# A change to a kernel

A Trainium2 kernel in Tile. Each change is traced through the code before it is run; then its result is given, and at the end why.

## The inputs

From the reference program:

~~~python
kernel_name = 'mk_gps_d1_gnn_r8_59c911'
~~~

The reference program's inputs, by name, type and shape:

~~~text
x: float32 [1250, 768]
src: int32 [21250]
dst: int32 [21250]
L0_gnn_norm_g: float32 [768]
L0_gnn_norm_b: float32 [768]
L0_gnn_W1: float32 [768, 768]
L0_gnn_a_src1: float32 [4, 192]
L0_gnn_a_dst1: float32 [4, 192]
L0_gnn_b1: float32 [768]
L0_gnn_W2: float32 [768, 192]
L0_gnn_a_src2: float32 [2, 96]
L0_gnn_a_dst2: float32 [2, 96]
L0_gnn_b2: float32 [192]
L0_gnn_Wu: float32 [960, 768]
L0_gnn_bu: float32 [768]
L0_mix_kqv_w: float32 [2304, 768]
L0_mix_kqv_b: float32 [2304]
L0_mix_proj_w: float32 [768, 768]
L0_mix_proj_b: float32 [768]
L0_mix_w: float32 [12, 32, 64]
L0_ffn_router_w: float32 [8, 768]
L0_ffn_w1: float32 [8, 256, 768]
L0_ffn_w2: float32 [8, 768, 256]
~~~

## The kernel

This version passes the check below. Parts that the changes do not touch are left out, as marked.

~~~python
from contextlib import ExitStack
import concourse.bass as bass
import concourse.tile as tile
from concourse import mybir
from concourse.masks import make_identity
from concourse._compat import with_exitstack
from concourse.bass_types import dram_disjoint_views
F32 = mybir.dt.float32
BF16 = mybir.dt.bfloat16
I32 = mybir.dt.int32
I16 = mybir.dt.int16
AF = mybir.ActivationFunctionType
ALU = mybir.AluOpType
AX = mybir.AxisListType
PSUM = bass.MemoryType.PSUM
N = 1250
D = 768
P = 125
NT = N // P
# ... lines 20 to 23 left out
NE, FI = 8, 256
NQ = NE + (2 * (P * NT // 2 - P) + P * NT + NE * (P - 1)) // P
DX = D + 2
NQ1 = (2 * N + NE * P // 2) // P
# ... lines 28 to 33 left out
NCH = NEDGE // P
# ... lines 35 to 39 left out
HW = HALF + 1
# ... lines 41 to 46 left out
GW = 198
HC = 196
CH = C1 // 2
# ... lines 50 to 59 left out
):
# ... lines 61 to 99 left out
    resp = ctx.enter_context(tc.tile_pool(name="resp", bufs=1))
    acc = resp.tile([P, NT, H1 * GW], F32, name="acc")
# ... lines 102 to 115 left out
    def transposed(psum, in_tile, cols, emit, tag, rows=P, bufs=None):
        for b0 in range(0, len(cols), 4):
            n = min(4, len(cols) - b0)
            pt = psum.tile([128, 4, P], F32, tag="tr", name=f"tr_{tag}_{b0}", bufs=bufs)
# ... lines 120 to 199 left out
    for name in ("dst", "src"):
        e_f = edc.tile([P, NCH], F32, name=f"{name}_f")
        edges[name] = e_f
        for c0, n in ((0, 128), (128, NCH - 128)):
            e_r = wgc.tile([128, P], F32, tag="er", name=f"er_{name}_{c0}", bufs=1)
            nc.vector.tensor_copy(e_r[:n, :], e_is[name, c0][:n, :])
            pt = ps.tile([P, 128], F32, tag="tr", name=f"pt_{name}_{c0}")
# ... lines 207 to 223 left out
    nc.vector.tensor_scalar(hi, edges["dst"], float(P), None, op0=ALU.subtract)
    nc.vector.tensor_tensor(off[:, 1, : NCH - SLACK], hi[:, : NCH - SLACK], mid[:, SLACK:], ALU.is_ge)
    nc.vector.tensor_reduce(bad[:, NT : NT + 1], off.rearrange("p a c -> p (a c)"), AX.X, ALU.max)
    def with_loops(rows, t):
        own = rows[:, t * P : (t + 1) * P]
        nc.vector.tensor_tensor(own, own, identb, ALU.add)
    def masked(pool, rows, t, bufs=None):
# ... lines 231 to 237 left out
    def adjacency():
        pe, due = {}, []
        first = {t: min(c for c in range(NCH) if t in tiles_of(c)) for t in range(NT)}
        last = {t: max(c for c in range(NCH) if t in tiles_of(c)) for t in range(NT)}
# ... lines 242 to 254 left out
        def turned_counts(t, cf):
            with_loops(cf, t)
            masked(adp, cf, t, bufs=1)
            for u0 in range(0, NT, 4):
                n = min(4, NT - u0)
                pt = ps.tile([128, 4, P], F32, tag="tr", name=f"ct_{t}_{u0}")
# ... lines 261 to 264 left out
        def later(c, fn, *args):
            due.append((c, fn, args))
        def chain(t, c):
            pi = counted(t)
            def second():
                cf = parted(t, pi)
                later(c + 7, turned_counts, t, cf)
            later(c + 3, second)
        for c in range(NCH):
# ... lines 274 to 286 left out
            for i, t in enumerate(tl):
                if c == first[t]:
                    pe[t] = ps.tile([P, 512], F32, tag="pe", name=f"pe_{t}")
                nc.tensor.matmul(
                    pe[t][:, : TH + 1], oh_d[:, i * P : (i + 1) * P], oh_s, start=(c == first[t]), stop=(c == last[t])
                )
                if c == last[t]:
                    later(c + 1, chain, t, c + 1)
            yield
        while due:
            due.sort(key=lambda d: d[0])
            d = due.pop(0)
            d[1](*d[2])
    steps = adjacency()
    def adj(n=NCH):
        for _ in range(n):
            if next(steps, 0) == 0:
# ... lines 304 to 306 left out
    for h in range(H2):
        for i in range(2):
            pr = wg.tile([CH, 2 * H1, C2], F32, tag="wT", name=f"pr_{h}_{i}", bufs=3)
            nc.vector.tensor_tensor(
                pr, R[:, :, h * (C2 + 1) : h * (C2 + 1) + C2],
                a2[:, i, h * C2 : (h + 1) * C2].unsqueeze(1).to_broadcast([CH, 2 * H1, C2]), ALU.mult,
            )
            nc.vector.tensor_reduce(R[:, :, score_col[h][i] : score_col[h][i] + 1], pr, AX.X, ALU.add)
# ... lines 315 to 322 left out
    for h in range(H1):
        wT = []
        for j in range(2):
            wT.append(wg.tile([CH, D], F32, tag="wT", name=f"wT_{h}_{j}", bufs=3))
            q0 = (2 * h + j) * CH
            for b0, n in ((0, 4), (4, 2)):
                pt = ps.tile([128, 4, 128], F32, tag="tr", name=f"w1t_{h}_{j}_{b0}")
                for i in range(n):
                    nc.tensor.transpose(pt[:CH, i, :], w1_sb[:, b0 + i, q0 : q0 + CH], ident)
# ... lines 332 to 342 left out
        for i, cb in enumerate((c1b, c0b)):
            pc = ps.tile([P, GW], F32, tag="ac", name=f"pc_{h}_{i}")
            for j in range(2):
                nc.tensor.matmul(
                    pc, vv[:, 2 * h + j, i : i + 1].to_broadcast([CH, P]), R[:, 2 * h + j, :],
# ... lines 348 to 351 left out
    for q in range(2 * H1):
        nc.tensor.matmul(
            pc2, b1T[:, q : q + 1].to_broadcast([CH, P]), R[:, q, :HC], start=(q == 0), stop=(q == 2 * H1 - 1)
# ... lines 355 to 360 left out
    def normalised(g):
        t0, t1 = g * GT, (g + 1) * GT
        for t in range(t0, t1):
            stats_of(ln, acc[:, t, :D], mv1[:, t, :], f"a{t}")
        rs1 = rstd_of(ln, mv1, "a", t0, t1)
        for t in range(t0, t1):
            xn = acc[:, t, :D]
            nc.vector.tensor_scalar(
                xn, xn, mv1[:, t, 0:1], rs1[:, t - t0 : t - t0 + 1], op0=ALU.subtract, op1=ALU.mult
            )
    def by_features(g):
        for t in range(g * GT, (g + 1) * GT):
            def keep_xn(b0, n, pt, t=t):
                nc.scalar.copy(xnT[:, b0 : b0 + n, t * P : (t + 1) * P], pt[:, :n, :])
            transposed(ps, acc[:, t, :D], BLOCKS, keep_xn, f"xn{t}")
    def spread(pool, psum, v, n, dram, r0, name):
        pt = psum.tile([128, 128], F32, tag="tr", name=f"pt_{name}")
# ... lines 378 to 388 left out
    def bounds(pool, psum, s, mx, heads, row0, name):
# ... lines 390 to 393 left out
        nc.vector.tensor_tensor(ab[:, :, 0, :], s[:, :, 1, :], mt, ALU.subtract)
        nc.vector.scalar_tensor_tensor(ab[:, :, 1, :], s[:, :, 1, :], SLOPE, mt, op0=ALU.mult, op1=ALU.subtract)
        spread(pool, psum, ab.rearrange("p h a t -> p (h a t)"), heads * 2 * NT, ab_d, row0, f"ab_{name}")
    def projected(pool, w_sb, part, g, tag, pump):
        pT = pool.tile([128, KD, GN], F32, tag="pT", name=f"pT_{tag}_{g}", bufs=1)
        sT = pool.tile([128, KD, GN], F32, tag="sT", name=f"sT_{tag}_{g}", bufs=1)
        for f0 in range(0, KD, 2):
            pk = pump.psum.tile([128, 2, GN], F32, tag="pk", name=f"pk_{tag}_{g}_{f0}")
# ... lines 402 to 415 left out
    class Pump:
        def __init__(self, psum, fn=lambda: None):
            self.psum, self.fn = psum, fn
# ... lines 419 to 421 left out
    with tc.tile_pool(name="kpp", bufs=1) as kpp:
# ... lines 423 to 433 left out
        for t in range(NT):
            stats_of(ln, acc[:, t, :D], mv2[:, t, :], f"b{t}")
# ... lines 436 to 438 left out
        for g in range(NG):
            kT, k2T = projected(kt, wk_sb, 0, g, "k", Pump(ps, lambda: adj(6)))
            for tt in range(GT):
# ... lines 442 to 448 left out
                nc.scalar.activation(kp, pkp.rearrange("p f m -> p (f m)"), AF.Exp)
# ... lines 450 to 455 left out
        nc.vector.tensor_reduce(nbad, pb, AX.X, ALU.add)
# ... lines 457 to 462 left out
        for t0, n in ((0, 4), (4, 4), (8, 2)):
            pst = ps.tile([2 * H1, 4 * P], F32, tag="tr", name=f"pst_{t0}")
# ... lines 465 to 476 left out
        def score_of(cb):
            return cb.rearrange("p (h c) -> p h c", c=GW)[:, :, HC : HC + 2].unsqueeze(3).to_broadcast(four)
        def of_tokens(v):
            return v.unsqueeze(1).unsqueeze(1).to_broadcast(four)
# ... lines 481 to 489 left out
        def maxima():
            for h0 in range(0, H1, 2):
                rows1 = rwp.tile([P, 2, N], F32, tag="rows", name=f"rows1_{h0}")
                for i in range(2):
                    nc.sync.dma_start(out=rows1[:, i, :], in_=to_all(sr_d, (h0 + i) * N, [[1, N]]))
                for t in range(NT):
                    nm = rwp.tile([P, N], BF16, tag="nm", name=f"nmr_{h0}_{t}", bufs=2)
                    nc.sync.dma_start(out=nm, in_=nm_d[t])
                    for i in range(2):
                        greatest(rwp, nm, rows1[:, i, :], mx1[:, h0 + i, t : t + 1], f"{t}_{h0 + i}")
                        yield
# ... lines 501 to 508 left out
        for r in range(3):
            pt = ps.tile([128, 128], F32, tag="tr", name=f"pks_{r}")
# ... lines 511 to 513 left out
        for k in range(KD):
            pS = ps.tile([128, NF], F32, tag="ac", name=f"pS_{k}")
            for t in range(NT):
                nc.tensor.matmul(pS, acc[:, t, k * 128 : (k + 1) * 128], kps[t], start=(t == 0), stop=(t == NT - 1))
            nc.scalar.copy(sT_[:, k, :], pS)
            for _ in range(4 if k >= 2 else 0):
                next(mxs, 0)
# ... lines 521 to 537 left out
    for t in range(NT):
        tmp = gt_.tile([P, H1 * GW], F32, tag="tmp", name=f"tmp_{t}")
        nc.vector.scalar_tensor_tensor(tmp, c1b, am2[:, t : t + 1], c0b, op0=ALU.mult, op1=ALU.add)
        for hf in range(2):
# ... lines 542 to 547 left out
            nc.vector.scalar_tensor_tensor(
                acc[:, t, cs], pg, rs2[:, t : t + 1], tmp[:, cs], op0=ALU.mult, op1=ALU.add
            )
            for _ in range(2 if hf else 1):
                next(mxs, 0)
        av = acc[:, t, :].rearrange("p (h c) -> p h c", c=GW)
        nc.gpsimd.memset(av[:, :, HC : HC + 1], 1.0)
    for _ in mxs:
        pass
    order_.__exit__(None, None, None)
    closed(gtp_, w12p_)
    def projected_values(psum, pj_sb):
        for r in range(3):
            for hf in range(2):
                pm = psum.tile([128, 384], F32, tag="ac", name=f"pm_{r}_{hf}")
# ... lines 563 to 569 left out
    def query(pool, psum, g, pump):
        qT, q2T = projected(pool, wq_sb, 1, g, "q", pump)
        for r in range(3):
            gs = slice(g * GN, (g + 1) * GN)
            pq = psum.tile([128, GN], F32, tag="ac", name=f"pq_{g}_{r}")
# ... lines 575 to 578 left out
            nc.scalar.activation(qpn[:, r, gs], pq, AF.Exp)
            pd = psum.tile([128, GN], F32, tag="ac", name=f"pd_{g}_{r}")
# ... lines 581 to 583 left out
            nc.vector.reciprocal(den, den)
# ... lines 585 to 591 left out
    with tc.If(flag > 0):
        with tc.tile_pool(name="gd", bufs=1) as gd, tc.tile_pool(name="ps_g", bufs=1, space=PSUM) as ps_g:
            for own, other in (("dst", "src"), ("src", "dst")):
                up = gd.tile([P, NCH], F32, tag="up", name=f"g_up_{own}")
                nc.vector.tensor_scalar(up, edges[other], float(HALF), None, op0=ALU.is_ge)
                gmod = gd.tile([P, NCH], F32, tag="gmod", name=f"g_mod_{own}")
                nc.vector.scalar_tensor_tensor(gmod, up, -float(HALF), edges[other], op0=ALU.mult, op1=ALU.add)
                gw = gd.tile([P, NCH], F32, tag="gw", name=f"g_wgt_{own}")
                nc.vector.tensor_scalar(gw, up, float(GBASE - 1), 1.0, op0=ALU.mult, op1=ALU.add)
                for tiles in PASSES:
                    nt = len(tiles)
                    sums = gd.tile([P, 2, 2, HW], F32, tag="acc", name=f"acc_{own}_{tiles[0]}")
                    nc.gpsimd.memset(sums[:, :nt], 0.0)
                    c = 0
                    for gi, size in enumerate(GROUPS):
                        pg = [
                            ps_g.tile([P, 2, 512], F32, tag=f"pg{i}", name=f"pg_{own}_{tiles[i]}_{gi}")
                            for i in range(nt)
                        ]
                        for j in range(size):
                            gs = gd.tile([P, HW], BF16, tag="gs", name=f"gs_{own}_{tiles[0]}_{c}", bufs=2)
# ... lines 613 to 615 left out
                            gt = gd.tile([P, 2 * P], BF16, tag="gt", name=f"gt_{own}_{tiles[0]}_{c}", bufs=2)
                            nc.vector.tensor_scalar(
                                gt[:, : nt * P], iota[:, tiles[0] * P : (tiles[0] + nt) * P],
                                edges[own][:, c : c + 1], None, op0=ALU.is_equal,
# ... lines 620 to 627 left out
                        for i in range(nt):
                            pi = gd.tile([P, HW], I32, tag="gpi", name=f"gpi_{own}_{tiles[i]}_{gi}")
                            nc.scalar.copy(pi.rearrange("p (a c) -> p a c", a=2), pg[i][:, :, :HB])
                            two = gd.tile([P, 2, HW], I32, tag="two", name=f"two_{own}_{tiles[i]}_{gi}")
                            nc.vector.tensor_scalar(two[:, 0, :], pi, GBASE - 1, None, op0=ALU.bitwise_and)
                            nc.vector.tensor_scalar(two[:, 1, :], pi, 12, None, op0=ALU.logical_shift_right)
                            nc.vector.tensor_tensor(sums[:, i], sums[:, i], two, ALU.add)
                    for i, t in enumerate(tiles):
                        full = gd.tile([P, N], F32, tag="full", name=f"full_{own}_{t}")
                        nc.vector.tensor_copy(full.rearrange("p (a c) -> p a c", a=2), sums[:, i, :, :HALF])
                        with_loops(full, t)
                        if own == "src":
# ... lines 640 to 650 left out
    TH_ = NT // 2
    HN = TH_ * P
    pa_, ps_pa = opened(name="ps_pa", bufs=1, space=PSUM)
    def attend(pool, s, sx, rowt, h, u, hf, hv, cw, pas, tag):
        e1 = pool.tile([P, HN], F32, tag="e1", name=f"e1_{tag}_{h}_{hf}_{u}", bufs=2)
        nc.scalar.activation(e1, rowt[:, 0, :], AF.Exp, bias=s[:, h, 0, u : u + 1])
        e2 = pool.tile([P, HN], F32, tag="e2", name=f"e2_{tag}_{h}_{hf}_{u}", bufs=2)
        nc.scalar.activation(e2, rowt[:, 1, :], AF.Exp, bias=sx[:, h, u : u + 1])
# ... lines 659 to 665 left out
    def row_tile(pool, h0, h, hf, tag):
        rowt = pool.tile([P, 2, HN], F32, tag="rowt", name=f"rowt_{tag}_{h}_{hf}", bufs=2)
        nc.sync.dma_start(out=rowt, in_=to_all(ab_d, ((h0 + h) * 2) * N + hf * HN, [[N, 2], [1, HN]]))
# ... lines 669 to 673 left out
    def first_layer():
        for h in range(H1):
            for hf in range(2):
                rowt = row_tile(gap, 0, h, hf, "a")
                pas = [ps_pa.tile([P, 256], F32, tag=f"pa{i}", name=f"pa_a_{h}_{hf}_{i}") for i in range(TH_)]
                for u in range(NT):
                    attend(gap, s1, s1x, rowt, h, u, hf, acc[:, u, h * GW : h * GW + HC + 1], HC + 1, pas, "a")
                    yield
                for i in range(TH_):
                    t = hf * TH_ + i
                    rden = gap.tile([P, 1], F32, tag="rden", name=f"rden_a_{h}_{t}", bufs=2)
                    nc.vector.reciprocal(rden, pas[i][:, HC : HC + 1])
# ... lines 686 to 688 left out
    q1_, q1 = opened(name="q1", bufs=1)
    fl = first_layer()
    for g in range(NG):
        query(q1, ps_b, g, Pump(ps_b, lambda: [next(fl, 0) for _ in range(2)]))
    pj_sb = weight(mw, proj_wT, "pj_sb", nc.sync)
    for _ in range(8):
        next(fl, 0)
    projected_values(ps_b, pj_sb)
    wu_sb = weight(mw, Wu[0:D, :], "wu_sb", nc.sync)
    for _ in fl:
        pass
# ... lines 700 to 718 left out
    psc_, ps_c = opened(name="ps_c", bufs=1, space=PSUM)
    def updates():
        for t in range(NT):
# ... lines 722 to 724 left out
            po = ps_c.tile([P, 2, 512], F32, tag="po", name=f"po_{t}")
            ts = slice(t * P, (t + 1) * P)
            for hf in range(2):
# ... lines 728 to 732 left out
                yield
            nc.scalar.copy(acc[:, t, :D].rearrange("p (a c) -> p a c", a=2), po[:, :, :384])
            nc.gpsimd.tensor_tensor(acc[:, t, :D], acc[:, t, :D], xr, ALU.add)
# ... lines 736 to 745 left out
    with tc.manual_schedule(engines={ET.PE, ET.Activation}):
        for _ in range(9):
            next(ups, 0)
        bounds(g2m, ps_c, s2, mx2, H2, H1 * 2 * NT, "g2")
        for _ in range(3):
            next(ups, 0)
    pcs = ps_c.tile([P, NE], F32, tag="tr", name="pcs")
# ... lines 753 to 764 left out
    def second_layer(h, hf):
        rowt = row_tile(gap, H1, h, hf, "b")
        pas = [ps_pa.tile([P, 256], F32, tag=f"pa{i}", name=f"pa_b_{h}_{hf}_{i}") for i in range(TH_)]
        for u in range(NT):
            attend(gap, s2, s2x, rowt, h, u, hf, h2[:, u, h * (C2 + 1) : (h + 1) * (C2 + 1)], C2 + 1, pas, "b")
            yield
        for i in range(TH_):
# ... lines 772 to 775 left out
            nc.vector.reciprocal(rden, pas[i][:, C2 : C2 + 1])
            nc.vector.tensor_scalar(o2s[t][:, h * C2 : (h + 1) * C2], pas[i][:, :C2], rden, None, op0=ALU.mult)
    oTs = {}
    def out_turned(psum, t, bufs=None):
# ... lines 780 to 783 left out
        transposed(psum, o2s[t], [(0, C2), (C2, C2)], keep_o2, f"o2{t}", bufs=bufs)
        oTs[t] = oT
    def updated(psum, t):
        oT = oTs.pop(t)
        po = psum.tile([P, 2, 512], F32, tag="po", name=f"po2_{t}", bufs=1)
# ... lines 789 to 794 left out
        xa = acc[:, t, :D].rearrange("p (a c) -> p a c", a=2)
        nc.vector.tensor_tensor(xa, po[:, :, :384], xa, ALU.add)
        stats_of(g2p, acc[:, t, :D], mv3[:, t, :], f"c{t}")
    x2Ts = {}
    def update_turned(psum, t, bufs=None):
# ... lines 800 to 802 left out
        transposed(psum, acc[:, t, :D], BLOCKS, keep_xm, f"xm{t}", bufs=bufs)
        x2Ts[t] = xT
    def logits(pl, t):
        xT = x2Ts.pop(t)
        for k in range(KD):
            nc.tensor.matmul(pl, xT[:, k, :], rw[:, k, :], start=(k == 0), stop=(k == KD - 1))
    rs3s = {}
    def stored(hf):
        t0, t1 = hf * TH_, (hf + 1) * TH_
        rs3 = rs3s[hf] = rstd_of(small, mv3, "c", t0, t1)
        nc.vector.tensor_copy(acc[:, t0:t1, D : D + 1], mv3[:, t0:t1, 0:1])
        nc.vector.tensor_copy(acc[:, t0:t1, D + 1 : DX], rs3.unsqueeze(2))
        for t in range(t0, t1):
            nc.sync.dma_start(out=x2_t[:, t, :], in_=acc[:, t, :DX])
            if not hf:
                nc.sync.dma_start(out=xh_t[:, t, :], in_=acc[:, t, :DX])
    for h in range(H2):
        for u, _ in enumerate(second_layer(h, 0)):
            if u % 5 in (1, 3):
                next(ups, 0)
    for _ in ups:
        pass
    closed(oup_, qpp_, mw_, mop_, xnp_)
    rtc = ctx.enter_context(tc.tile_pool(name="rtc", bufs=1))
    ew1p = ctx.enter_context(tc.tile_pool(name="ew1p", bufs=1))
    ew1 = ew1p.tile([128, NE, KD, FI], F32, name="ew1")
    for e_ in range(NE):
        nc.sync.dma_start(out=ew1[:, e_], in_=w1T[e_].rearrange("(k p) i -> p k i", p=128))
    share = rtc.tile([P, NQ], F32, name="share")
    take = rtc.tile([P, 3, NQ], I32, name="take")
    whose = rtc.tile([P, NQ], I32, name="whose")
    used = rtc.tile([1, 1], I32, name="used")
# ... lines 835 to 840 left out
    places = rtc.tile([P, NQ], F32, name="places")
    nc.gpsimd.iota(places, pattern=[[1, NQ]], base=0, channel_multiplier=0, allow_small_or_imprecise_dtypes=True)
# ... lines 843 to 846 left out
    nc.vector.tensor_tensor(low_i[:, 0, :], ids_i, low_i[:, 1, :], ALU.subtract)
# ... lines 848 to 851 left out
    before = rtc.tile([P, NE, NE], F32, name="before")
    nc.gpsimd.memset(before, 0.0)
    for i in range(1, NE):
        nc.gpsimd.memset(before[:, i, 0:i], 1.0)
    lg = rtc.tile([P, NT, NE], F32, name="lg")
    rank = rtc.tile([P, NT, NE], F32, name="rank")
    sel = rtc.tile([P, NT, NE], F32, name="sel")
    pick = rtc.tile([P, NT, 2, NE], F32, name="pick")
    pos = rtc.tile([P, NT, NE], F32, name="pos")
# ... lines 861 to 872 stand in the diff
        for b in bufs:
            nc.gpsimd.memset(b[:, :pad, :], 0.0)
        nc.gpsimd.memset(bufs[0][:, pad : pad + 1, :], start)
        src_v = v if len(v.shape) > 2 else v.unsqueeze(2)
        nc.vector.tensor_copy(bufs[0][:, pad + 1 :, :], src_v[:, : n - 1, :])
        step, cur = 1, 0
        while step < n:
            a, b = bufs[cur], bufs[1 - cur]
            nc.vector.tensor_tensor(b[:, pad:, :], a[:, pad:, :], a[:, pad - step : pad + n - step, :], ALU.add)
            step, cur = 2 * step, 1 - cur
        return bufs[cur][:, pad:, :]
    def picked(i, hs, v, of):
        n = hs.stop - hs.start
        each2 = rtc.tile([P, NT, 2, NE], F32, tag="each2", name=f"each2_{i}_{hs.start}")
        nc.vector.tensor_tensor(each2[:, :n], of[:, hs], v, ALU.mult)
# ... lines 888 to 906 stand in the diff
        nc.vector.tensor_scalar(sel[:, hs], rank[:, hs], 2.0, None, op0=ALU.is_lt)
        yield
        pcum = psum.tile([P, 2, TH_, NE], F32, tag="rt" if hf else "tr", name=f"pcum_{hf}", bufs=1)
        nc.tensor.matmul(pcum[:, 0], upper, sel[:, hs], start=True, stop=True)
        nc.tensor.matmul(pcum[:, 1], ones[:P, :P], sel[:, hs], start=True, stop=True)
        for k in range(2):
# ... lines 913 to 919 stand in the diff
        if hf:
            nc.vector.tensor_tensor(cum, cum, first.unsqueeze(1).to_broadcast(three), ALU.add)
        nc.vector.tensor_tensor(loads[hf], cum[:, TH_ - 1, :], tot[:, TH_ - 1, :], ALU.add)
        nc.vector.tensor_tensor(pos[:, hs], pcum[:, 0], cum, ALU.add)
        picked(0, hs, pos[:, hs].unsqueeze(2).to_broadcast([P, TH_, 2, NE]), pick)
        over2 = rtc.tile([P, TH_ * 2, NT - 1], F32, tag="over2", name=f"over2_{hf}")
        nc.vector.tensor_tensor(
            over2, at[:, 0, hs].rearrange("p t k -> p (t k)").unsqueeze(2).to_broadcast([P, TH_ * 2, NT - 1]),
            tens[:, 1:].unsqueeze(1).to_broadcast([P, TH_ * 2, NT - 1]), ALU.is_ge,
        )
        nc.vector.tensor_reduce(nth[:, hs].rearrange("p t k -> p (t k)"), over2, AX.X, ALU.add)
        nc.vector.scalar_tensor_tensor(r_[:, hs], nth[:, hs], -float(P), at[:, 0, hs], op0=ALU.mult, op1=ALU.add)
    def rows_of(hf):
        hs = slice(hf * TH_, (hf + 1) * TH_)
        nc.vector.tensor_tensor(
            oh_r[:, hf * NT : (hf + 1) * NT, :],
            r_[:, hs].rearrange("p t k -> p (t k)").unsqueeze(2).to_broadcast([P, NT, P]),
            col.unsqueeze(1).to_broadcast([P, NT, P]), ALU.is_equal,
        )
    def first_tiles(psum):
        h0, two0 = slice(0, TH_), [P, TH_, 2, NE]
        nc.vector.tensor_scalar(first, loads[0], float(P), None, op0=ALU.max)
        m0 = rtc.tile([P, TH_, 2], F32, name="m0")
        nc.vector.tensor_scalar(m0, nth[:, h0], 1.0, None, op0=ALU.is_lt)
        pick0 = rtc.tile(two0, F32, name="pick0")
        nc.vector.tensor_tensor(pick0, pick[:, h0], m0.unsqueeze(3).to_broadcast(two0), ALU.mult)
        what0 = rtc.tile([P, TH_ * 2, 2, NE], BF16, name="what0")
        for i in range(2):
            nc.vector.tensor_tensor(
# ... lines 949 to 962 stand in the diff
            out_turned(ps_c, t)
            updated(ps_c, t)
            yield
        stored(0)
        for t in range(TH_):
            update_turned(ps_c, t)
            yield
            pl = ps_c.tile([P, NE], F32, tag="tr", name=f"plg_{t}")
            logits(pl, t)
            nc.scalar.copy(lraw[:, t, :], pl)
# ... lines 973 to 979 stand in the diff
            next(fh, 0)
# ... lines 981 to 994 stand in the diff
        )
# ... lines 996 to 1002 stand in the diff
            nc.scalar.activation(xm, xg[:, :D], AF.Identity, bias=nb, scale=xg[:, D + 1 : DX])
        else:
            nc.vector.tensor_scalar(
                xm, xg[:, :D], xg[:, D : D + 1], xg[:, D + 1 : DX], op0=ALU.subtract, op1=ALU.mult
            )
        xms[q] = xm
    def turned(q):
        xT = exa.tile([128, KD, P], F32, tag="xTe", name=f"xTe_{q}")
        def keep_x(b0, n, pt):
# ... lines 1012 to 1018 stand in the diff
            e_r = nc.values_load(
                whose[0:1, q : q + 1], engines=[mybir.EngineType.PE], min_val=0, max_val=NE - 1,
                skip_runtime_bounds_check_because="a count of experts, at most NE - 1 by the min above",
            )
            whose_r[q] = bass.ds(e_r, 1)
        xT = xts.pop(q)
        ph = ps_x.tile([P, FI], F32, tag="ph", name=f"ph_{q}", bufs=2)
        for k in range(KD):
            nc.tensor.matmul(
# ... lines 1028 to 1037 stand in the diff
        def keep_h(b0, n, pt):
            if q < NE:
                nc.scalar.copy(hT, pt[:, :n, :])
            else:
# ... lines 1042 to 1075 stand in the diff
    ntl = rtc.tile([P, NE], F32, name="ntl")
    q_ = rtc.tile([P, NT, 2], F32, name="q_")
    slot = rtc.tile([P, NT, 2], F32, name="slot")
    later = rtc.tile([P, NT, 2], F32, name="later")
    end = rtc.tile([P, NE], F32, name="end")
# ... lines 1081 to 1089 stand in the diff
        nc.vector.tensor_tensor(
            dst.rearrange("p (t k) q -> p t k q", k=2), oh, v.unsqueeze(3).to_broadcast(list(oh.shape)), ALU.mult
# ... lines 1092 to 1098 stand in the diff
        plist = ps_x.tile([P, 2, w], F32, tag="rt", name=f"plist_{q0}")
        for i in range(NT * 2):
            nc.tensor.matmul(plist, oh_r[:, i, :], what[:, i], start=(i == 0), stop=(i == NT * 2 - 1))
        nc.vector.tensor_copy(list_i[:, :, q0:q1], plist)
        nc.vector.tensor_tensor(take[:, 0, q0:q1], list_i[:, 0, q0:q1], list_i[:, 1, q0:q1], ALU.add)
        big_e = [P, w, NE]
        past = rtc.tile(big_e, F32, tag="past", name=f"past_{q0}")
        nc.vector.tensor_tensor(
            past, places[:, q0:q1].unsqueeze(2).to_broadcast(big_e), end.unsqueeze(1).to_broadcast(big_e), ALU.is_gt
        )
# ... lines 1109 to 1131 stand in the diff
        nc.vector.tensor_tensor(share[:, q0:q1], share[:, q0:q1], lists[:, 0, :], ALU.add)
        goal = rtc.tile([P, 2, w], F32, tag="goal", name=f"goal_{q0}")
        nc.vector.scalar_tensor_tensor(
            goal[:, 0, :], lists[:, 4, :], float(P), lists[:, 5, :], op0=ALU.mult, op1=ALU.add
        )
        nc.vector.tensor_tensor(goal[:, 1, :], list_i[:, 0, q0:q1], list_i[:, 1, q0:q1], ALU.add)
        nc.vector.scalar_tensor_tensor(
            goal, goal, -BIG, lists[:, 3:4, :].to_broadcast([P, 2, w]), op0=ALU.add, op1=ALU.mult
        )
        nc.vector.tensor_scalar(take[:, 1:3, q0:q1], goal, BIG, None, op0=ALU.add)
    def routed():
# ... lines 1143 to 1155 stand in the diff
        nc.vector.tensor_tensor(
            over, loads[1].unsqueeze(2).to_broadcast([P, NE, NT - 1]),
            tens[:, 1:].unsqueeze(1).to_broadcast([P, NE, NT - 1]), ALU.is_gt,
        )
        nc.vector.tensor_reduce(ntl, over, AX.X, ALU.add)
        beg = scan(ntl, NE, 4, "beg", float(NE - 1))
# ... lines 1162 to 1199 stand in the diff
        picked(2, slice(0, NT), comb.unsqueeze(2).to_broadcast(two), pick)
        rest = at[:, 2]
        for i in range(3):
            nc.vector.tensor_copy(parts[i], rest)
            if i < 2:
                nxt = rtc.tile([P, NT, 2], F32, name=f"rest_{i}")
# ... lines 1206 to 1212 stand in the diff
        po = ps_x.tile([P, 2, 512], F32, tag="po", name=f"po3_{q}")
        for hf in range(2):
            for c in range(2):
                nc.tensor.matmul(
                    po[:, hf, :384], hT[:, c, :],
                    ew2[:, e_r, c, hf * 384 : (hf + 1) * 384].rearrange("p o n -> p (o n)"),
                    start=(c == 0), stop=(c == 1),
                )
        y = exb.tile([P, D], F32, tag="y", name=f"y_{q}", bufs=3)
        nc.scalar.activation(
            y.rearrange("p (a c) -> p a c", a=2), po[:, :, :384], AF.Copy, scale=share[:, q : q + 1]
        )
        if keep:
            nc.sync.dma_start(out=y_d[q * P : (q + 1) * P, :], in_=y)
        kept[q] = y
        nc.vector.tensor_tensor(xg[:, :D], xg[:, :D], y, ALU.add)
        sums[q] = xg[:, :D]
    def fetch_half(q):
        if q > 0:
            nc.gpsimd.indirect_dma_start(
                out=halves[:, q % BEHIND, :], out_offset=None, in_=y_d[0 : q * P, :],
                in_offset=bass.IndirectOffsetOnAxis(ap=take[:, 1, q : q + 1], axis=0),
                bounds_check=q * P - 1, oob_is_err=False,
            )
    def hand_out(q):
        fin = sums.pop(q)
        if q > 0:
            nc.vector.tensor_tensor(fin, fin, halves[:, q % BEHIND, :], ALU.add)
        return nc.gpsimd.indirect_dma_start(
            out=outs[q][:, :], out_offset=bass.IndirectOffsetOnAxis(ap=take[:, 2, q : q + 1], axis=0),
            in_=fin, in_offset=None, bounds_check=N - 1, oob_is_err=False,
# ... lines 1244 to 1302 stand in the diff
            asked += 1
        if asked < NQ1 and asked - given < BEHIND:
            continue
        final = hand_out(given)
        given += 1
    manual_.__exit__(None, None, None)
    with tc.issue_after(final.ins):
# ... lines 1310 to 1326 stand in the diff
            hand_out(q)
def kernel(**inputs):
    import numpy as np
    import concourse.bacc as bacc
    from concourse.bass_utils import run_bass_kernel_spmd
    a = {k.removeprefix("L0_gnn_"): np.asarray(v) for k, v in inputs.items()}
    kqv_b = a["L0_mix_kqv_b"]
    laid = {
# ... lines 1335 to 1361 left out
    for name, v in laid.items():
        v = np.ascontiguousarray(v)
        arrays[f"in_{name}"] = v
        args.append(nc.dram_tensor(f"in_{name}", v.shape, mybir.dt.from_np(v.dtype), kind="ExternalInput").ap())
    args.append(nc.dram_tensor("out_0", (N, D), F32, kind="ExternalOutput").ap())
# ... lines 1367 to 1370 left out
~~~

## The check

Each version is built for the chip and then run in the instruction-level simulator with its race detector on. The run must end, and the outputs must be finite and agree with the reference within bounds. A version can fail by a data race, a semaphore race, a deadlock, NaN or inf, wrong values, a read of memory that it has not written, or a refusal by the build. The simulator fills memory that was never written with NaN and refuses most reads of bytes that still belong to an earlier tile. Tile gives a tile its slot at its first write; tiles of one tag take their slots in the order in which the code first writes them, while other ready work may be reordered; a deadlock over slots is found when the kernel is built.

## Change 1, to the kernel above

~~~diff
--- before.py
+++ after.py
@@ -861,12 +861,18 @@
     at = rtc.tile([P, 3, NT, 2], F32, name="at")
     nth = rtc.tile([P, NT, 2], F32, name="nth")
     r_ = rtc.tile([P, NT, 2], F32, name="r_")
-    oh_r = rtc.tile([P, NT * 2, P], BF16, name="oh_r")
+    big = rtc.tile([P, 5 * DX], F32, name="big")
+    def carved(o, a, b, c=None):
+        v = big.bitcast(BF16)[:, o : o + a * b * (c or 1)]
+        return v.rearrange("p (a b) -> p a b", a=a) if c is None else v.rearrange("p (a b c) -> p a b c", a=a, b=b)
+    oh_r = carved(0, NT * 2, P)
     pickb = rtc.tile([P, NT, 2, NE], F32, name="pickb")
     nthq = rtc.tile([P, NT, 2], F32, name="nthq")
     first = rtc.tile([P, NE], F32, name="first")
     list_i = rtc.tile([P, 2, NQ], F32, name="list_i")
     loads = [rtc.tile([P, NE], F32, name=f"load_{i}") for i in range(2)]
+    red = rtc.tile([P, 4, NT], F32, name="red")
+    prob = rtc.tile([P, NT, NE], F32, name="prob")
     def scan(v, n, pad, name, start=0.0):
         w = v.shape[2] if len(v.shape) > 2 else 1
         bufs = [rtc.tile([P, pad + n, w], F32, tag=f"{name[:3]}{i}", name=f"{name}_{i}") for i in range(2)]
@@ -888,19 +894,22 @@
         nc.vector.tensor_reduce(at[:, i, hs, :], each2[:, :n], AX.X, ALU.add)
     def placed(psum, hf, pl):
         hs = slice(hf * TH_, (hf + 1) * TH_)
-        three, big = [P, TH_, NE], [P, TH_, NE, NE]
+        three, big8 = [P, TH_, NE], [P, TH_, NE, NE]
         off = rtc.tile(three, F32, tag="off", name=f"off_{hf}")
         nc.vector.tensor_tensor(
             off, mv3[:, hs, 0:1].to_broadcast(three), csum.unsqueeze(1).to_broadcast(three), ALU.mult
         )
         nc.vector.tensor_tensor(off, pl, off, ALU.subtract)
         nc.vector.tensor_tensor(lg[:, hs], off, rs3s[hf].unsqueeze(2).to_broadcast(three), ALU.mult)
-        cmp = rtc.tile(big, F32, tag="cmp", name=f"cmp_{hf}")
-        eq = rtc.tile(big, F32, tag="eq", name=f"eq_{hf}")
-        others = lg[:, hs].unsqueeze(2).to_broadcast(big)
-        own = lg[:, hs].unsqueeze(3).to_broadcast(big)
+        if hf:
+            nc.vector.tensor_reduce(red[:, 0, :], lg, AX.X, ALU.max)
+            nc.vector.tensor_tensor(prob, lg, red[:, 0, :].unsqueeze(2).to_broadcast([P, NT, NE]), ALU.subtract)
+            nc.scalar.activation(prob, prob, AF.Exp)
+        cmp, eq = (big[:, 3010 + 320 * i : 3330 + 320 * i].rearrange("p (t a b) -> p t a b", t=TH_, a=NE) for i in range(2))
+        others = lg[:, hs].unsqueeze(2).to_broadcast(big8)
+        own = lg[:, hs].unsqueeze(3).to_broadcast(big8)
         nc.vector.tensor_tensor(eq, others, own, ALU.is_equal)
-        nc.vector.tensor_tensor(eq, eq, before.unsqueeze(1).to_broadcast(big), ALU.mult)
+        nc.vector.tensor_tensor(eq, eq, before.unsqueeze(1).to_broadcast(big8), ALU.mult)
         nc.vector.tensor_tensor(cmp, others, own, ALU.is_gt)
         nc.vector.tensor_tensor(cmp, cmp, eq, ALU.add)
         nc.vector.tensor_reduce(rank[:, hs], cmp, AX.X, ALU.add)
@@ -913,7 +922,6 @@
             nc.vector.tensor_scalar(pick[:, hs, k, :], rank[:, hs], float(k), None, op0=ALU.is_equal)
         if hf:
             nc.scalar.copy(pickb[:, hs], pick[:, hs])
-            yield
         tot = rtc.tile(three, F32, tag="tot", name=f"tot_{hf}")
         nc.vector.tensor_copy(tot, pcum[:, 1])
         cum = scan(tot, TH_, 4, f"cum_{hf}")
@@ -949,14 +957,15 @@
                 what0[:, :, i, :].rearrange("p (t k) e -> p t k e", k=2), pick0,
                 ids[:, i, h0].unsqueeze(2).unsqueeze(3).to_broadcast(two0), ALU.mult,
             )
-        plist = psum.tile([P, 2, NE], F32, tag="tr", name="plist_0")
+        nc.vector.tensor_tensor(pickb[:, h0], pick[:, h0], pick0, ALU.subtract)
+        picked(1, h0, places[:, :NE].unsqueeze(1).unsqueeze(1).to_broadcast(two0), pick0)
+        nc.vector.tensor_tensor(nthq[:, h0], nth[:, h0], at[:, 1, h0], ALU.add)
+        yield
+        plist = psum.tile([P, 2, NE], F32, tag="tr", name="plist_0", bufs=3)
         for i in range(TH_ * 2):
             nc.tensor.matmul(plist, oh_r[:, i, :], what0[:, i], start=(i == 0), stop=(i == TH_ * 2 - 1))
         nc.vector.tensor_copy(list_i[:, :, :NE], plist)
         nc.vector.tensor_tensor(take[:, 0, :NE], list_i[:, 0, :NE], list_i[:, 1, :NE], ALU.add)
-        nc.vector.tensor_tensor(pickb[:, h0], pick[:, h0], pick0, ALU.subtract)
-        picked(1, h0, places[:, :NE].unsqueeze(1).unsqueeze(1).to_broadcast(two0), pick0)
-        nc.vector.tensor_tensor(nthq[:, h0], nth[:, h0], at[:, 1, h0], ALU.add)
     lraw = rtc.tile([P, TH_, NE], F32, name="lraw")
     def first_half():
         for t in range(TH_):
@@ -973,7 +982,6 @@
         for _ in placed(ps_c, 0, lraw):
             pass
         rows_of(0)
-        first_tiles(ps_c)
     fh = first_half()
     for h in range(H2):
         for _ in second_layer(h, 1):
@@ -981,14 +989,17 @@
     for _ in fh:
         pass
     closed(gap_, pa_, psc_)
-    AHEAD, BEHIND, LAG = 4, 3, 7
+    AHEAD, BEHIND, LAG = 6, 3, 6
     exa = ctx.enter_context(tc.tile_pool(name="exa", bufs=2))
     ps_x = ctx.enter_context(tc.tile_pool(name="ps_x", bufs=1, space=PSUM))
-    whose_r, xgs, xms, xts, hws, hts, sums, kept = {}, {}, {}, {}, {}, {}, {}, {}
+    whose_r, xgs, xms, xts, phs, hws, hts, sums, kept = {}, {}, {}, {}, {}, {}, {}, {}, {}
     outs = dram_disjoint_views(out, NQ)
-    room = [acc[:, t, :DX] for t in range(NT)]
-    def gather(q):
-        xg = room[q % len(room)]
+    spare = exa.tile([P, 3, DX], F32, name="spare", bufs=1)
+    room = [acc[:, t, :DX] for t in range(TH_)] + [spare[:, i, :] for i in range(3)]
+    room += [acc[:, t, :DX] for t in range(TH_, NT)] + [big[:, i * DX : (i + 1) * DX] for i in range(5)]
+    assert len(room) == 18
+    def gather(q, xg=None):
+        xg = room[q % len(room)] if xg is None else xg
         nc.gpsimd.indirect_dma_start(
             out=xg, out_offset=None, in_=xh_d[:, :] if q < NE else x2_d[:, :],
             in_offset=bass.IndirectOffsetOnAxis(ap=take[:, 0, q : q + 1], axis=0),
@@ -996,7 +1007,7 @@
         xgs[q] = xg
     def normed(q):
         xg = xgs[q]
-        xm = exa.tile([P, D], F32, tag="xm", name=f"xme_{q}")
+        xm = exa.tile([P, D], F32, tag="xm", name=f"xme_{q}", bufs=1)
         if q < NE:
             nb = exa.tile([P, 1], F32, tag="nb", name=f"nb_{q}")
             nc.vector.scalar_tensor_tensor(nb, xg[:, D : D + 1], -1.0, xg[:, D + 1 : DX], op0=ALU.mult, op1=ALU.mult)
@@ -1012,7 +1023,7 @@
             nc.scalar.copy(xT[:, b0 : b0 + n, :], pt[:, :n, :])
         transposed(ps_x, xms.pop(q), BLOCKS, keep_x, f"xe{q}", bufs=3)
         xts[q] = xT
-    def hidden(q):
+    def products(q):
         if q < NE:
             whose_r[q] = slice(q, q + 1)
         else:
@@ -1028,10 +1039,12 @@
                 ph, xT[:, k, :], ew1[:, whose_r[q], k, :].rearrange("p o i -> p (o i)"),
                 start=(k == 0), stop=(k == KD - 1),
             )
-        sg = exa.tile([P, FI], F32, tag="sg", name=f"sg_{q}", bufs=1)
-        nc.scalar.activation(sg, ph, AF.Sigmoid)
+        phs[q] = ph
+    def gated(q):
+        ph = phs.pop(q)
         hw = exa.tile([P, FI], F32, tag="hw", name=f"hw_{q}")
-        nc.vector.tensor_tensor(hw, sg, ph, ALU.mult)
+        nc.scalar.activation(hw, ph, AF.Sigmoid)
+        nc.vector.tensor_tensor(hw, hw, ph, ALU.mult)
         hws[q] = hw
     def hidden_turned(q):
         hT = exa.tile([128, 2, P], F32, tag="hT", name=f"hT_{q}", bufs=LAG + 1)
@@ -1042,34 +1055,42 @@
                 nc.vector.tensor_copy(hT, pt[:, :n, :])
         transposed(ps_x, hws.pop(q), [(0, 128), (128, 128)], keep_h, f"he{q}", bufs=3)
         hts[q] = hT
-    for q in range(TH_):
-        gather(q)
     manual_ = tc.manual_schedule(engines={ET.PE, ET.DVE, ET.Activation, ET.Pool})
     manual_.__enter__()
     plg = ps_x.tile([P, TH_, NE], F32, tag="rt", name="plg")
+    ft = first_tiles(ps_x)
     for i in range(TH_ + 3):
         if i < TH_:
             out_turned(ps_x, TH_ + i, bufs=3)
+        if i == 0:
+            next(ft)
         if 2 <= i <= TH_ + 1:
             update_turned(ps_x, TH_ + i - 2, bufs=3)
+        if i == TH_ + 1:
+            stored(1)
         if 1 <= i <= TH_:
             updated(ps_x, TH_ + i - 1)
+        if i == 1:
+            for _ in ft:
+                pass
+            for q in range(NE):
+                gather(q)
         if i >= 3:
             logits(plg[:, i - 3, :], TH_ + i - 3)
         if i == TH_:
-            stored(1)
-            for q in range(TH_, NE):
-                gather(q)
-        if i >= TH_:
-            normed(i - TH_)
+            normed(0)
+        if i == TH_ + 1:
+            turned(0)
+            normed(1)
+        if i == TH_ + 2:
+            turned(1)
+            normed(2)
     closed(g2p_, h2p_, cntp_)
     ew2p = ctx.enter_context(tc.tile_pool(name="ew2p", bufs=1, side="right"))
     ew2 = ew2p.tile([128, NE, 2, D], F32, name="ew2")
     for e_ in range(NE):
         nc.sync.dma_start(out=ew2[:, e_], in_=w2T[e_].rearrange("(c p) n -> p c n", p=128))
     exb = ctx.enter_context(tc.tile_pool(name="exb", bufs=1))
-    more_room = exb.tile([P, 3, DX], F32, name="more_room")
-    room += [more_room[:, i, :] for i in range(3)]
     halves = exb.tile([P, BEHIND, D], F32, name="halves")
     nc.gpsimd.memset(halves, 0.0)
     over = rtc.tile([P, NE, NT - 1], F32, name="over")
@@ -1081,9 +1102,9 @@
     parts = [rtc.tile([P, NT, 2], BF16, name=f"part_{i}") for i in range(3)]
     two = [P, NT, 2, NE]
     def told(oh, q0, q1):
-        big_q = [P, NT, 2, q1 - q0]
+        big_q = list(oh.shape)
         nc.vector.tensor_tensor(
-            oh, q_.unsqueeze(3).to_broadcast(big_q),
+            oh, q_[:, : big_q[1]].unsqueeze(3).to_broadcast(big_q),
             places[:, q0:q1].unsqueeze(1).unsqueeze(1).to_broadcast(big_q), ALU.is_equal,
         )
     def listed(dst, oh, v):
@@ -1092,7 +1113,7 @@
         )
     def tokens(oh, q0, q1):
         w = q1 - q0
-        what = rtc.tile([P, NT * 2, 2, w], BF16, tag="what", name=f"what_{q0}")
+        what = carved(4900, NT * 2, 2, w)
         for i in range(2):
             listed(what[:, :, i, :], oh, ids[:, i, :].unsqueeze(2).to_broadcast([P, NT, 2]))
         yield
@@ -1109,23 +1130,22 @@
         own_e = rtc.tile([P, w], F32, tag="own_e", name=f"own_e_{q0}")
         nc.vector.tensor_reduce(own_e, past, AX.X, ALU.add)
         nc.vector.tensor_scalar(whose[:, q0:q1], own_e, float(NE - 1), None, op0=ALU.min)
-    def roles(oh, q0, q1):
+    def roles(oh, q0, q1, o, n):
         w = q1 - q0
-        more = rtc.tile([P, NT * 2, 6, w], BF16, tag="more", name=f"more_{q0}")
+        more = carved(o, n * 2, 6, w)
         for i in range(3):
-            listed(more[:, :, i, :], oh, parts[i])
-        yield
-        listed(more[:, :, 3, :], oh, later)
+            listed(more[:, :, i, :], oh, parts[i][:, :n])
+        listed(more[:, :, 3, :], oh, later[:, :n])
         for i, v in ((4, q_), (5, r_)):
             for k in range(2):
                 nc.vector.tensor_tensor(
                     more[:, :, i, :].rearrange("p (t k) q -> p t k q", k=2)[:, :, k, :], oh[:, :, k, :],
-                    v[:, :, 1 - k : 2 - k].to_broadcast([P, NT, w]), ALU.mult,
+                    v[:, :n, 1 - k : 2 - k].to_broadcast([P, n, w]), ALU.mult,
                 )
         yield
         pmore = ps_x.tile([P, 6, w], F32, tag="rt", name=f"pmore_{q0}")
-        for i in range(NT * 2):
-            nc.tensor.matmul(pmore, oh_r[:, i, :], more[:, i], start=(i == 0), stop=(i == NT * 2 - 1))
+        for i in range(n * 2):
+            nc.tensor.matmul(pmore, oh_r[:, i, :], more[:, i], start=(i == 0), stop=(i == n * 2 - 1))
         lists = rtc.tile([P, 6, w], F32, tag="lists", name=f"lists_{q0}")
         nc.vector.tensor_copy(lists, pmore)
         nc.vector.tensor_tensor(share[:, q0:q1], lists[:, 1, :], lists[:, 2, :], ALU.add)
@@ -1143,13 +1163,6 @@
         pl = placed(ps_x, 1, plg)
         next(pl)
         yield
-        next(pl)
-        def each(v):
-            return v.unsqueeze(2).to_broadcast([P, NT, NE])
-        red = rtc.tile([P, 4, NT], F32, name="red")
-        nc.vector.tensor_reduce(red[:, 0, :], lg, AX.X, ALU.max)
-        nc.vector.tensor_tensor(lg, lg, each(red[:, 0, :]), ALU.subtract)
-        nc.scalar.activation(lg, lg, AF.Exp)
         for _ in pl:
             pass
         yield
@@ -1162,38 +1175,38 @@
         picked(1, slice(0, NT), beg.rearrange("p e o -> p o e").unsqueeze(1).to_broadcast(two), pickb)
         nc.vector.tensor_tensor(q_[:, :TH_], nthq[:, :TH_], at[:, 1, :TH_], ALU.add)
         nc.vector.tensor_tensor(q_[:, TH_:], nth[:, TH_:], at[:, 1, TH_:], ALU.add)
+        rows_of(1)
         yield
-        rows_of(1)
-        oh_q = rtc.tile([P, NT, 2, NQ1], BF16, tag="oh_q", name="oh_q")
-        told(oh_q[:, :, :, NE:], NE, NQ1)
-        tk = tokens(oh_q[:, :, :, NE:], NE, NQ1)
+        oh_b = carved(5540, NT, 2, NQ1 - NE)
+        told(oh_b, NE, NQ1)
+        nc.vector.tensor_tensor(end, beg.rearrange("p e o -> p (e o)"), ntl, ALU.add)
+        tk = tokens(oh_b, NE, NQ1)
         next(tk)
-        nc.vector.tensor_tensor(end, beg.rearrange("p e o -> p (e o)"), ntl, ALU.add)
+        def each(v):
+            return v.unsqueeze(2).to_broadcast([P, NT, NE])
+        nc.vector.tensor_reduce(red[:, 1, :], prob, AX.X, ALU.add)
+        nc.vector.reciprocal(red[:, 2, :], red[:, 1, :])
+        nc.vector.tensor_tensor(prob, prob, each(red[:, 2, :]), ALU.mult)
+        imp = rtc.tile([P, NE], F32, name="imp")
+        nc.vector.tensor_reduce(imp, prob.rearrange("p t e -> p e t"), AX.X, ALU.add)
         yield
         for _ in tk:
             pass
-        nc.vector.tensor_scalar(used, end[0:1, NE - 1 : NE], 1.0, None, op0=ALU.add)
-        yield
-        nc.vector.tensor_reduce(red[:, 1, :], lg, AX.X, ALU.add)
-        nc.vector.reciprocal(red[:, 2, :], red[:, 1, :])
-        nc.vector.tensor_tensor(lg, lg, each(red[:, 2, :]), ALU.mult)
-        imp = rtc.tile([P, NE], F32, name="imp")
-        nc.vector.tensor_reduce(imp, lg.rearrange("p t e -> p e t"), AX.X, ALU.add)
         pim = ps_x.tile([P, NE], F32, tag="rt", name="pim")
         nc.tensor.matmul(pim, ones[:P, :P], imp, start=True, stop=True)
+        nc.vector.tensor_scalar(used, end[0:1, NE - 1 : NE], 1.0, None, op0=ALU.add)
         nc.vector.scalar_tensor_tensor(slot, q_, float(P), r_, op0=ALU.mult, op1=ALU.add)
         for k in range(2):
             nc.vector.tensor_tensor(later[:, :, k], slot[:, :, k], slot[:, :, 1 - k], ALU.is_gt)
-        told(oh_q[:, :, :, :NE], 0, NE)
         run = rtc.tile([P, NE], F32, name="run")
         nc.vector.tensor_scalar(run, pim, 1.0, 1.0 - 0.9, op0=ALU.subtract, op1=ALU.mult)
         nc.vector.tensor_scalar(run, run, 1.0, 0.01, op0=ALU.add, op1=ALU.add)
-        yield
         rrun = rtc.tile([P, NE], F32, name="rrun")
         nc.vector.reciprocal(rrun, run)
-        comb = rtc.tile([P, NT, NE], F32, name="comb")
-        nc.vector.tensor_tensor(lg, lg, rrun.unsqueeze(1).to_broadcast([P, NT, NE]), ALU.mult)
-        nc.vector.tensor_tensor(comb, sel, lg, ALU.mult)
+        nc.vector.tensor_tensor(prob, prob, rrun.unsqueeze(1).to_broadcast([P, NT, NE]), ALU.mult)
+        yield
+        comb = lg
+        nc.vector.tensor_tensor(comb, sel, prob, ALU.mult)
         nc.vector.tensor_reduce(red[:, 3, :], comb, AX.X, ALU.add)
         nc.vector.reciprocal(red[:, 3, :], red[:, 3, :])
         nc.vector.tensor_tensor(comb, comb, each(red[:, 3, :]), ALU.mult)
@@ -1206,7 +1219,15 @@
                 nc.vector.tensor_tensor(nxt, rest, parts[i], ALU.subtract)
                 rest = nxt
         yield
-        for _ in roles(oh_q, 0, NQ1):
+        oh_a = carved(6180, TH_, 2, NE)
+        told(oh_a, 0, NE)
+        first_ones = roles(oh_a, 0, NE, 2500, TH_)
+        next(first_ones)
+        yield
+        for _ in first_ones:
+            pass
+        yield
+        for _ in roles(oh_b, NE, NQ1, 2980, NT):
             yield
     def halved(q, keep=True):
         e_r, xg, hT = whose_r.pop(q), xgs.pop(q), hts.pop(q)
@@ -1244,59 +1265,41 @@
         )
     rt = routed()
     next(rt)
-    turned(0)
-    turned(1)
-    hidden(0)
+    products(0)
     done, given, got, asked = 0, 0, NE, 0
     for k in range(NQ1):
-        two_of_them = LAG <= k and done < k + 1
-        if k < LAG:
-            next(rt, 0)
-            if k + 3 < NQ1:
-                normed(k + 3)
+        gated(k)
+        if k + 2 < NQ1:
             turned(k + 2)
-            hidden_turned(k)
-            hidden(k + 1)
-            if k == 3:
-                while got < NE + 4:
-                    gather(got)
-                    got += 1
-            elif k > 3 and got < len(room):
-                gather(got)
-                got += 1
-            continue
-        if k == LAG:
-            for _ in rt:
-                pass
-        last = k + 2 >= NQ1
-        pair = done < k
-        hidden_turned(k)
+        next(rt, 0)
+        n = min(2, k - done) if k >= LAG else 0
+        if k == NQ1 - 1:
+            n = 1
+        if n and k > LAG:
+            halved(done)
+            done, n = done + 1, n - 1
         if k + 3 < NQ1:
             normed(k + 3)
-        if pair or k == NQ1 - 2:
+        if k + 1 < NQ1:
+            products(k + 1)
+        if n:
             halved(done)
             done += 1
-        if k + 1 < NQ1:
-            if not pair and not last:
-                turned(k + 2)
-            hidden(k + 1)
-        if done <= k:
-            halved(done, keep=done < NQ1 - 1)
-            done += 1
-        if pair and k + 2 < NQ1:
-            turned(k + 2)
+        hidden_turned(k)
         while asked < done - 1:
             if asked - given == BEHIND:
                 hand_out(given)
                 given += 1
             fetch_half(asked)
             asked += 1
-        if given == 0:
+        if given == 0 < done:
             hand_out(given)
             given += 1
-        while got < min(given + len(room), k + 1 + AHEAD + 1, NQ1):
+        while k >= 3 and got < min(given + len(room), k + 1 + AHEAD, NQ1 if k >= 8 else len(room) - 5):
             gather(got)
             got += 1
+    halved(NQ1 - 1, keep=False)
+    assert done == NQ1 - 1
     while given < NQ1:
         if asked < NQ1 and asked - given < BEHIND:
             fetch_half(asked)
@@ -1310,17 +1313,20 @@
         more_tiles = nc.values_load(used[0:1, 0:1], min_val=0, max_val=NQ)
     with tc.If(more_tiles > NQ1):
         nc.sync.dma_start(out=y_d[(NQ1 - 1) * P : NQ1 * P, :], in_=kept[NQ1 - 1])
-        oh_m = rtc.tile([P, NT, 2, NQ - NQ1], BF16, tag="oh_q", name="oh_m")
+        for i in range(2):
+            rows_of(i)
+        oh_m = carved(5540, NT, 2, NQ - NQ1)
         told(oh_m, NQ1, NQ)
-        for gen in (tokens(oh_m, NQ1, NQ), roles(oh_m, NQ1, NQ)):
+        for gen in (tokens(oh_m, NQ1, NQ), roles(oh_m, NQ1, NQ, 2980, NT)):
             for _ in gen:
                 pass
         for q in range(NQ1, NQ):
-            gather(q)
+            gather(q, acc[:, q - NQ1, :DX])
         for q in range(NQ1, NQ):
             normed(q)
             turned(q)
-            hidden(q)
+            products(q)
+            gated(q)
             hidden_turned(q)
             halved(q, keep=q < NQ - 1)
             fetch_half(q)
~~~

### Trace

1. The diff in order:
   - A new rtc tile `big` [125, 3850] F32 takes in `oh_r`, `cmp`/`eq`, `what`, `more` and `oh_q` as views. `red` moves and `prob` is new.
   - `placed` computes `prob` when hf is 1 and loses one yield.
   - `first_tiles` becomes a generator run on `ps_x`, with `plist` in tag "tr", bufs=3.
   - AHEAD and LAG become 6. `spare` replaces `more_room`, and `room` has 18 entries, five of them in `big`.
   - `xm` drops to bufs=1. `hidden` splits into `products` and `gated`, and `sg` goes.
   - The second-half loop, `told`, `tokens`, `roles`, `routed`, the main loop and the overflow branch are reordered.

2. Constants: NT=10, TH_=5, DX=770, NE=8. NQ = 8 + (1000+1250+992)//125 = 33, and NQ1 = 3000//125 = 24. `big` holds 7700 bf16 elements per partition.

3. Do the views in `big` collide? In bf16 elements:
   - `oh_r` is 0..2500.
   - `more` for the first tiles is 2500 + 10·6·8 = ..2980.
   - `more` for the rest is 2980 + 20·6·16 = ..4900.
   - `what` is 4900 + 640 = ..5540, and `oh_b` is 5540..5860.
   - `oh_a` is 6180..6260.
   - `cmp` is F32 3010..3330, so 6020..6660, and `eq` is 6660..7300.

   Only `oh_a` and `cmp` overlap. `cmp` is last read by the `rank` reduce before the loop, and `oh_a` is written at trip 5 on the same tile, so Tile orders the pair. All offsets are element-aligned and everything ends below 7700.

4. Is the name `big` shadowed? `placed` now uses `big8` locally, so the generator over `big[:, 3010 + 320 * i : ...]` sees the tile.

5. `first_tiles` timing. `next(ft)` at i=0 writes `first`, `what0`, `pickb[:, h0]` and `nthq[:, h0]`. At i=1 the remainder forms `plist`, `list_i` and `take[:, 0, :NE]`, then gathers 0..7 are issued. `rows_of(0)` ran in `first_half`, so `oh_r` rows 0..9 exist. `first` is ready before `placed(ps_x, 1, plg)` adds it. Each reader has an earlier writer.

6. Do gathers 0..7 at i=1 overwrite live rows? They target `acc` tiles 0..4 and `spare`. Tiles 0..4 were stored and transposed in `first_half`, and those reads are recorded on `acc`. `updated` at i=1..5 touches tiles 5..9 only. Gathers 0..7 read `xh_d`, written by `stored(0)`. `stored(1)` at i=6 follows `updated` of tile 9 at i=5, and `update_turned(9)` only reads `acc`. Nothing live is lost.

7. PSUM in `ps_x`: "tr" takes 3 banks, "rt" 1, "ph" 2 and "po" 2, which is the 8 banks that the Trainium skill's PSUM page states. `plist` shares "tr" with the same bufs=3. `pcum` in "rt" follows the last read of `plg`, which is `off` before the first yield. `pim` follows both vector reads of the tokens `plist`. No ring stalls on itself.

8. `xm` with one slot: `normed(0)` at i=5; `turned(0)` then `normed(1)` at i=6; `turned(1)` then `normed(2)` at i=7. In the loop, `turned(k+2)` precedes `normed(k+3)`. "xTe" has two slots, and `turned(k+2)` follows `products(k)`, issued one trip earlier. "ph" has two slots: `products(k+1)` comes after `gated(k)`. Could the single slot close a cycle? Each reader is emitted ahead of the next writer on every engine involved, so it does not.

9. `gated` writes Sigmoid into `hw` and multiplies in place by `ph`. That is one PSUM input for VectorE, legal by the Trainium skill's PSUM page.

10. Steps of `rt`:
    - Before the loop: `sel`, `prob`.
    - k=0: the rest of `placed`.
    - k=1: `q_`, `rows_of(1)`.
    - k=2: `oh_b`, `end`, `what`, `imp`.
    - k=3: `take[:, 0, 8:24]`, `whose`, `later`.
    - k=4: `comb`, `parts`.
    - k=5: `oh_a`, first `more`.
    - k=6: `share` and `take` for 0..7.
    - k=7: second `more`.
    - k=8: the remaining `share` and `take`, then the end.

    `prob` is written under `if hf`, after both halves of `lg`. `comb = lg` overwrites `lg` only after its comparisons.

11. May `roles(oh_a, 0, NE, 2500, TH_)` omit the second half's tokens? `first` is max(loads[0], P), so second-half positions begin at 125 or later and never enter slot 0. Rows 0..9 of `oh_r` cover token tiles 0..4 with both choices. `told` cuts `q_` to 5 tiles, matching [125, 5, 2, 8]. The sum is unchanged.

12. Main loop counts. At k=6, n=2, the k>LAG branch is skipped and `halved(0)` runs; its `share` was formed earlier in that trip. At k=7 tiles 1 and 2 go, k=8 takes 3 and 4, k=11 takes 9 and 10, and k=12 takes 11 alone. `halved(8)` falls at k=10, after `share[8]` at k=8. At k=23 `halved(22)` brings done to 23, then `halved(23, keep=False)`; the assert holds. Each `hts[q]` was formed at trip q, before its use. At most seven `hT` live, and LAG+1 is 7.

13. Gathers. k=3 reaches got=10, after `take[:, 0, 8:24]` in that trip. k=6 and 7 stop at 13, and k=8 reaches 15. So `big` slots, first used by q=13, are written after the last `oh_r` and `more` matmuls of trip 8. `normed(8)` is at k=5 and `normed(13)` at k=10, both already gathered. q=18 reuses room[0] at k=12, when given is 8. By k=17 got is 24.

14. `fetch_half` and `hand_out`: k=6 hands out tile 0, with `take[:, 2, 0]` ready. k=7 fetches 1, k=8 fetches 2 and 3, and at k=9 `asked - given` reaches 3, so 1 and 2 go first. The three slots of `halves` are never overrun. `fetch_half(q)` needs y 0..q-1, stored since asked is at most done-2.

15. The overflow branch. Gathers destroyed `oh_r`, and both `rows_of` calls rebuild it from `r_`, which still lives. All 24 tiles are handed out by then, so `big` and `acc` are free. With w=9: `what` ends at 5260, `oh_m` at 5720, `more` at 4060. Tiles 24..32 use `acc` 0..8, within ten.

16. Space: rtc loses about 13960 bytes and gains about 15720. exa gains 9240 and drops 3072+1024+1000 or so, while exb later loses 9240. The early phase grows by near 6 KB. The pools around it are partly left out, so the total cannot be formed; no printed line shows an excess.

17. Forecast: no fault is established. The riskiest access is the gather of q=13 into `big[:, 0:770]` over `oh_r`; the `NQ1 if k >= 8 else len(room) - 5` bound, after `next(rt, 0)` has ended at k=8, closes it. What remains is the unsummed space and byte tracking through `bitcast`. A pass is expected.

Verdict before the run: it passes the check (chance of passing: 82 in 100).

### Result

The version passed the check. It also gave the right result on a Trainium2 chip.

## Why change 1 passed

A near version produced NaN or inf:

~~~text
NonfiniteError: the PE array's copy of I-21190's weights has 110 nan elements, 0.7040000000000001%
~~~

From that version to this one:

~~~diff
--- before.py
+++ after.py
@@ -1296,5 +1296,5 @@
             hand_out(given)
             given += 1
-        while k >= 3 and got < min(given + len(room), k + 1 + AHEAD, NQ1):
+        while k >= 3 and got < min(given + len(room), k + 1 + AHEAD, NQ1 if k >= 8 else len(room) - 5):
             gather(got)
             got += 1
~~~

The easiest place to break is the reuse of `big`. `oh_r` fills its bf16 elements 0 to 2500, and `room[13]` is `big[:, 0:770]` in F32, that is bf16 elements 0 to 1540: `oh_r[:, i, :]` for i = 0 to 11 and part of i = 12. The last ordinary reader of `oh_r` is the second `roles` call. Its `more` is written at k=7, and its `nc.tensor.matmul(pmore, oh_r[:, i, :], ...)` is issued only by `next(rt, 0)` at k=8.

The near version's bound was `min(given + len(room), k + 1 + AHEAD, NQ1)`. At k=7 given is 1, so the bound is 14 and `gather(13)` comes one trip before those matmuls. In program order they then read gathered floats as bf16 one-hots.

The message fits: NaN in the PE array's weights, and 110 of 125 × 125 = 15625 is 0.704%, the size of one `oh_r[:, i, :]`. That the blamed instruction is one of these matmuls is likely; the message names no tile.

`NQ1 if k >= 8 else len(room) - 5` holds got at 13 through k=7. At k=8 the gathers of 13 and 14 follow `next(rt, 0)` in the code, so Tile's tracking puts those writes behind the matmul reads. The rule comes from the code's order; the message shows the breach.

The trace in hindsight. Step 13 decided it, with step 10's schedule: no tile beyond 12 is gathered until trip 8's matmuls are issued. Step 17 named the same access and line.

Three side claims are false. Step 7, "both vector reads of the tokens `plist`": there is one, `nc.vector.tensor_copy(list_i[:, :, q0:q1], plist)`; `take` reads `list_i`. Step 14, "asked is at most done-2": true of fetches inside the loop, but the tail fetches 22 and 23 while done is 23; `y` 0 to 22 is stored by then, so the conclusion stands. Step 16, "rtc loses about 13960 bytes" and "near 6 KB": the old `more` came from `roles(oh_q, 0, NQ1)` with w=24, which is 5760 bytes, so rtc loses about 15880, slightly more than it gains, and the early phase grows by near 4 KB.

Step 16 rested on left-out pools; the build's success settles the space doubt, and the pass settles the `bitcast` doubt for this schedule. Whether the run entered the overflow branch of step 15 is not printed.

To carry over. When a buffer still read by a stepwise generator is lent to a prefetch ring, find the trip that issues its last read and the trip in which the ring first reaches that slot, and check their order within the trip.
